# A change to a kernel

A Trainium2 kernel in raw Bass. Each change is traced through the code before it is run; then its result is given, and at the end why.

## The inputs

From the reference program:

~~~python
kernel_name = 'mk_metaformer_d1_conv_nhwc128_r4_08de2f'
~~~

The reference program's inputs, by name, type and shape:

~~~text
x: float32 [16, 56, 56, 32]
L0_conv_w_qkv: float32 [32, 96]
L0_conv_b_qkv: float32 [96]
L0_conv_w_proj: float32 [32, 32]
L0_conv_b_proj: float32 [32]
L0_conv_rel_table: float32 [169, 4]
L0_ffn_router_w: float32 [32, 8]
L0_ffn_router_b: float32 [8]
L0_ffn_expert_w: float32 [8, 32, 32]
L0_ffn_expert_b: float32 [8, 32]
~~~

## The kernel

This version passes the check below. Parts that the changes do not touch are left out, as marked.

~~~python
from contextlib import ExitStack
import numpy as np
import concourse.bass as bass
from concourse import mybir
F32 = mybir.dt.float32
F32R = mybir.dt.float32r
BF16 = mybir.dt.bfloat16
ALU = mybir.AluOpType
ACT = mybir.ActivationFunctionType
AX = mybir.AxisListType.X
IMAGES, SIDE, C = 16, 56, 32
WS, SHIFT, HEADS = 7, 3, 4
D = C // HEADS
SCALE = float(D) ** -0.5
N = WS * WS
E = 8
UNITS = 16
ROWS = 2 * SIDE
A = 4
Q = 16
TOK = A * WS
COLS = Q * N
# ... lines 23 to 28 left out
LN1_EPS, LN2_EPS = 1e-6, 1e-5
# ... lines 30 to 36 left out
MIX_PRODUCTS = (5, 9, 13, 16)
TOP2_STEPS = 22
# ... lines 39 to 42 left out
LATE = ("wt", "mix", "mix_drain", "final", "store")
SIDE_TASKS = {
# ... lines 45 to 52 left out
    (2, 0): [("mix", 9), ("mix_drain", 0), ("mix", 10), ("place", 0), ("x2t", 0), ("mix", 11)],
    (2, 1): [],
    (2, 2): [("norm1_square", 0), ("qk", 3), ("x2t", 1), ("mix", 12)],
    (2, 3): [("norm1_scale", 0), ("router", 0), ("top2", 0), ("kmask", 1)],
    (3, 0): [("mix", 13), ("top2", 1), ("mix", 14), ("replicate", 0), ("top2", 2), ("v", 0), ("mix", 15), ("top2_exp", 0)],
    (3, 1): [("v", 1), ("top2", 3), ("place", 1), ("mix", 16)],
    (3, 2): [("top2", 4), ("mix_drain", 1), ("ob", 0), ("final", 0), ("top2", 5)],
    (3, 3): [("ot", 0), ("final", 1), ("top2", 6), ("store", 0), ("top2", 7), ("ob", 1)],
}
PRE_NAMES = (("xt", 0), ("xt", 1), ("qk", 0), ("qk", 1), ("qk", 2), ("qk", 3), ("v", 0), ("v", 1), ("ob", 0), ("ob", 1))
TOKEN_NAMES = (("y", 0), ("y", 1), ("x2t", 0), ("x2t", 1), ("router", 0))
SHARED_BANK = {"xt": ("pre", 0), "qk": ("pre", 2), "v": ("pre", 6), "ob": ("pre", 8), "ot": ("ot", 0),
               "y": ("token", 0), "x2t": ("token", 2), "router": ("token", 4)}
SUM_STARTS = {5: 0, 13: 1}
ON_ACC = {("ot", 1), ("xt", 1), ("qk", 0), ("y", 1), ("ot", 0), ("ob", 0), ("router", 0), ("x2t", 1)}
# ... lines 68 to 71 left out
                yield name, i
            elif name == "mix" and i in SUM_STARTS:
                yield "sum", SUM_STARTS[i]
BANK_ORDER = list(bank_order())
def on_acc(name, i):
    return name == "sum" or (name, i) in ON_ACC
PROLOGUE = (
    (0, "load"), (0, "norm1_center"), (0, "norm1_square"), (0, "norm1_scale"), (0, "xt"), (0, "xt"), (0, "prepare"),
# ... lines 80 to 87 stand in the diff
    def __init__(self, n, slab, par, number=None):
        self.n, self.slab, self.par = n, slab, par
        self.number = number
    def has_before(self, back):
        return self.number is None or self.number >= back
    def has_after(self):
        return self.number is None or self.number < UNITS - 1
    def after(self):
        return Unit(self.n + 1, None, None)
    def before(self, back):
        return Unit(self.n - back, None, None)
    def moved(self, by):
        if self.number is None:
            return Unit(self.n + by, None, None)
        return fixed(self.n + by) if 0 <= self.n + by < UNITS else None
def fixed(n):
    return Unit(n, n // 2, n % 2, n)
def macro_step(older, post, att, ahead, next_unit):
    def side(place):
        for name, i in SIDE_TASKS.get(place, ()):
            unit = (next_unit if name in NORM1 else ahead if name in PRE_ORDER else
                    older if name in LATE else att if (name, i) == ("ot", 0) else post)
            if unit is not None:
                yield name, unit, i
    for g in range(GROUPS):
        yield "scores", att, g
        yield from side((g, 0))
        unit, k = (att, g + 1) if g + 1 < GROUPS else (ahead, 0)
        if unit is not None:
# ... lines 117 to 120 left out
        if unit is not None:
            yield "shift", unit, k
        yield from side((g, 3))
def program(eng):
    unit = [fixed(n) for n in range(UNITS)] + [None, None]
# ... lines 126 to 128 left out
        seen.append((n, name))
        yield name, unit[n], k
    yield from macro_step(None, None, *unit[0:3])
    yield from macro_step(None, *unit[0:4])
    yield from macro_step(*unit[0:5])
    yield from macro_step(*unit[1:6])
    for n in range(2, UNITS - 2):
        yield from macro_step(*unit[n:n + 5])
# ... lines 137 to 142 stand in the diff
        for _ in range(count):
            if chains[chain]:
                yield chains[chain].pop(0)
    for chain in chains:
        yield from chain
def shape_constants():
    jj, ii = np.arange(N) // WS, np.arange(N) % WS
    late = lambda t: (t >= WS - SHIFT).astype(int)
# ... lines 151 to 163 left out
    for part in range(3):
        for a in range(A):
            for e in range(E):
# ... lines 167 to 169 left out
    rank = np.tile(np.arange(E, 0, -1, dtype=np.float32), (128, 1))
# ... lines 171 to 179 left out
def side_by_side(parts, cols):
    whole = np.zeros((128, sum(cols.values())), np.float32)
# ... lines 182 to 213 left out
def metaformer_block(nc, x, weights, rel_table, consts, consts_bf16, out):
    with ExitStack() as ctx:
        def sb(name, shape, dt=F32):
            return ctx.enter_context(nc.sbuf_tensor(name, shape, dt))
        def bank(name):
            return ctx.enter_context(nc.psum_tensor(name, [128, 512], F32))
# ... lines 220 to 223 left out
        for tile, cols in ((weight_tile, WEIGHT_COLS), (const_tile, CONST_COLS), (const_bf16_tile, CONST_BF16_COLS)):
# ... lines 225 to 250 left out
        minus_half, minus_1_c, plus_1_c, eps1, eps2 = (
            sb(n, [ROWS, TOK]) for n in ("minus_half", "minus_1_c", "plus_1_c", "eps1", "eps2"))
# ... lines 253 to 273 left out
        x2 = [sb(f"x2_{i}", [ROWS, A, WS, C]) for i in range(2)]
        xo = sb("xo", [ROWS, A, WS, C])
        xc2 = sb("xc2", [ROWS, WS, A, C])
        st2 = sb("st2", [ROWS, 5, TOK])
        x2t = sb("x2t", [128, COLS])
        logits, pick1, pick2 = (sb(n, [ROWS, TOK, E]) for n in ("logits", "pick1", "pick2"))
        tmp, mixw, mix_rest = (sb(n, [ROWS, TOK, E]) for n in ("tmp", "mixw", "mix_rest"))
        top = sb("top", [ROWS, 8, TOK])
        w_parts = sb("w_parts", [ROWS, WS, 3, A * E], BF16)
        wt = sb("wt", [96, COLS], BF16)
        x4 = [sb(f"x4_{i}", [128, A, COLS]) for i in range(2)]
        zt = sb("zt", [128, A, HALF])
        ps_win = ctx.enter_context(nc.psum_tensor("ps_win", [128, A, 512], F32))
        ps_pv, ps_shared, ps_acc, ps_weight = bank("ps_pv"), bank("ps_shared"), bank("ps_acc"), bank("ps_weight")
        per_unit = {
# ... lines 289 to 297 left out
            "scores_filled": GROUPS, "probs_ready": GROUPS, "pv_done": GROUPS, "pv_drained": GROUPS,
            "sums_inverted": GROUPS, "o_ready": GROUPS,
            "ot_filled": 2, "ot_drained": 2, "sum_drained": 2,
            "token_filled": TOKEN_FILLS, "token_drained": TOKEN_FILLS,
            "weight_filled": WEIGHT_FILLS, "weight_drained": WEIGHT_FILLS,
            "top2_step": TOP2_STEPS, "gap_exp": 1, "x4_first": 16 * A, "x4_ready": 16 * 3, "mixed": 4,
        }
        def sem(name):
            return ctx.enter_context(nc.semaphore(name))
# ... lines 307 to 318 left out
        sum2 = sem("sum2")
        mean2 = sem("mean2")
        centered2 = sem("centered2")
        squared2 = sem("squared2")
        sqsum2 = sem("sqsum2")
        meansq2 = sem("meansq2")
        var2 = sem("var2")
        rstd2 = sem("rstd2")
        normed2 = sem("normed2")
# ... lines 328 to 340 left out
        pv_drained = sem("pv_drained")
# ... lines 342 to 346 left out
        token_filled = sem("token_filled")
        token_drained = sem("token_drained")
        weight_filled = sem("weight_filled")
        weight_drained = sem("weight_drained")
# ... lines 351 to 364 left out
        def upto(name, unit, i=None):
            k = per_unit[name]
            return unit.n * k + (k if i is None else i + 1)
        def over(s, n):
            return s.unsqueeze(2).to_broadcast([s.shape[0], s.shape[1], n])
        def pieces(dram, tile, unit):
            view = tile.rearrange("p j k c -> p (j k) c")
            for b in range(2):
                for r0, r1 in ROW_CUTS:
                    for c0, c1 in COL_CUTS:
                        h = (r0 + SHIFT) % SIDE
                        w = (TOK * unit.par + c0 + SHIFT) % SIDE
                        yield (view[SIDE * b + r0:SIDE * b + r1, c0:c1, :],
                               dram[unit.slab * 2 + b, h:h + r1 - r0, w:w + c1 - c0, :])
        def rel_loads():
            line = (2 * WS - 1) * HEADS
            for g in range(2):
                for mj in range(WS):
                    row = PAD * g + mj * WS
                    yield (rel_raw[row:row + WS, :, :, :].rearrange("p i j h -> p i (j h)"),
                           bass.AP(rel_table.tensor, rel_table.offset + mj * HEADS, [[line, WS], [line, WS], [1, WS * HEADS]]))
        rel_list = list(rel_loads())
        def shared_bank(name, i):
            return ps_acc if on_acc(name, i) else ps_shared
        def ot_bank(u, i):
            return ps_shared if u.number == UNITS - 1 and i else shared_bank("ot", i)
        def pre_bank(v, fill):
# ... lines 392 to 402 stand in the diff
            return shared_bank(*TOKEN_NAMES[fill])
        block = ctx.enter_context(nc.Block())
        @block.sync
        def _(sp):
            def load(v, _):
                if v.has_before(1):
                    sp.wait_ge(centered1, upto("centered1", v.before(1)))
                    sp.wait_ge(x_kept_ready, upto("x_kept_ready", v.before(1)))
                for tile, dram in pieces(x, xin, v):
                    sp.dma_start(tile, dram).then_inc(x_loaded, 16)
            def replicate(w, _):
                sp.wait_ge(token_drained, upto("token_drained", w, 3))
                if w.has_before(2):
                    sp.wait_ge(mixed, upto("mixed", w.before(2)))
                x4p = x4[w.par]
                for a in range(A):
                    sp.dma_start(x4p[0:C, a, :], x2t[C * a:C * a + C, :]).then_inc(x4_first, 16)
                sp.wait_ge(x4_first, upto("x4_first", w))
                for e in range(1, 4):
# ... lines 422 to 428 stand in the diff
            for step, unit, i in program(sp):
                if step == "load":
                    load(unit, i)
                    if unit.number == 0:
                        sp.wait_ge(rel_zeroed, 1)
                        for dst, src in rel_list:
                            sp.dma_start(dst, src).then_inc(rel_loaded, 16)
                elif step == "replicate":
# ... lines 437 to 439 left out
            sp.wait_ge(out_stored, UNITS * per_unit["out_stored"])
        @block.gpsimd
        def _(pool):
            def norm1_center(v, _):
                pool.wait_ge(sum1, upto("sum1", v))
                nc.gpsimd.tensor_tensor(st1[:, 1, :], st1[:, 0, :], minus_1_c[:, :], ALU.mult).then_inc(mean1, 1)
                pool.wait_ge(mean1, upto("mean1", v))
                if v.has_before(1):
                    pool.wait_ge(pre_filled, upto("pre_filled", v.before(1), 1))
                nc.gpsimd.tensor_tensor(
                    xc1[:, :, :, :], xin.rearrange("p j k c -> p k j c"),
                    st1[:, 1, :].rearrange("p (j k) -> p k j", j=A).unsqueeze(3).to_broadcast([ROWS, WS, A, C]),
                    ALU.add).then_inc(centered1, 1)
            def norm1_scale(v, _):
                pool.wait_ge(sqsum1, upto("sqsum1", v))
                nc.gpsimd.tensor_tensor(st1[:, 3, :], st1[:, 2, :], plus_1_c[:, :], ALU.mult).then_inc(meansq1, 1)
                pool.wait_ge(meansq1, upto("meansq1", v))
                nc.gpsimd.tensor_tensor(st1[:, 3, :], st1[:, 3, :], eps1[:, :], ALU.add).then_inc(var1, 1)
                pool.wait_ge(var1, upto("var1", v))
                nc.gpsimd.tensor_tensor(st1[:, 4, :], st1[:, 3, :], minus_half[:, :], ALU.pow).then_inc(rstd1, 1)
                pool.wait_ge(rstd1, upto("rstd1", v))
                pool.wait_ge(squared1, upto("squared1", v))
                xc = xc1[:, :, :, :].rearrange("p k j c -> p (k j) c")
                nc.gpsimd.tensor_tensor(xc, xc, over(st1[:, 4, :], C), ALU.mult).then_inc(normed1, 1)
            def keep(v, _):
                pool.wait_ge(x_loaded, upto("x_loaded", v))
                if v.number == 0:
                    pool.wait_ge(weights_loaded, 32)
                if v.has_before(2):
                    pool.wait_ge(token_drained, upto("token_drained", v.before(2), 1))
                nc.gpsimd.tensor_tensor(
                    x_kept[v.par].rearrange("p j k c -> p (j k) c"), xin.rearrange("p j k c -> p (j k) c"),
                    proj_bias.unsqueeze(1).to_broadcast([ROWS, TOK, C]), ALU.add).then_inc(x_kept_ready, 1)
            def norm2_center(w, _):
                pool.wait_ge(sum2, upto("sum2", w))
                nc.gpsimd.tensor_tensor(st2[:, 1, :], st2[:, 0, :], minus_1_c[:, :], ALU.mult).then_inc(mean2, 1)
                pool.wait_ge(mean2, upto("mean2", w))
                if w.has_before(1):
                    pool.wait_ge(token_filled, upto("token_filled", w.before(1), 3))
                nc.gpsimd.tensor_tensor(
                    xc2[:, :, :, :], x2[w.par].rearrange("p j k c -> p k j c"),
# ... lines 481 to 486 stand in the diff
                nc.gpsimd.tensor_tensor(st2[:, 3, :], st2[:, 3, :], eps2[:, :], ALU.add).then_inc(var2, 1)
                pool.wait_ge(var2, upto("var2", w))
                nc.gpsimd.tensor_tensor(st2[:, 4, :], st2[:, 3, :], minus_half[:, :], ALU.pow).then_inc(rstd2, 1)
                pool.wait_ge(rstd2, upto("rstd2", w))
                pool.wait_ge(squared2, upto("squared2", w))
                xc = xc2[:, :, :, :].rearrange("p k j c -> p (k j) c")
                nc.gpsimd.tensor_tensor(xc, xc, over(st2[:, 4, :], C), ALU.mult).then_inc(normed2, 1)
            def place(v, i):
                pool.wait_ge(pre_drained, upto("pre_drained", v, 2 + 2 * i))
                if v.has_before(1):
                    pool.wait_ge(scores_filled, upto("scores_filled", v.before(1), 2 * i + 1))
                nc.gpsimd.tensor_tensor(turn[:, 2 * v.par + i:2 * v.par + i + 1], minus_half[0:1, 0:1], minus_half[0:1, 0:1], ALU.add)
                for h in range(HEADS):
                    nc.gpsimd.tensor_scalar(qbd[i][:, :, h, :], qp[v.par][:, 8 * i:8 * i + 8, :], head_rows[:, h:h + 1], 1.0,
                                            ALU.mult, ALU.mult).then_inc(q_placed, 1)
            def pv(u, g):
                pool.wait_ge(pv_drained, upto("pv_drained", u, g))
                pool.wait_ge(pre_drained, upto("pre_drained", u))
                o = on[:, g, :, :].rearrange("p k r -> p (k r)")
                nc.gpsimd.tensor_tensor(o, o, obs[u.par][:, g, :, :, :, :].rearrange("p k a h d -> p (k a h d)"),
                                        ALU.add).then_inc(o_ready, 1)
            at = [0]
            def link(ins, w):
                ins.then_inc(top2_step, 1)
                pool.wait_ge(top2_step, upto("top2_step", w, at[0]))
                at[0] += 1
            def top2(w, i):
                tt = nc.gpsimd.tensor_tensor
                if i == 5:
                    at[0] = PROBS_STEP
                    pool.wait_ge(top2_step, upto("top2_step", w, PROBS_STEP - 1))
                    link(tt(pick1[:, :, :], pick1[:, :, :], over(top[:, 5, :], E), ALU.mult), w)
                    link(tt(pick2[:, :, :], pick2[:, :, :], over(top[:, 4, :], E), ALU.mult), w)
                    link(tt(mixw[:, :, :], pick1[:, :, :], pick2[:, :, :], ALU.add), w)
                    return
                parts = [w_parts[:, :, k, :] for k in range(3)]
                view = lambda t: t[:, :, :].rearrange("p (k j) e -> p k (j e)", j=A)
                whole, rest = view(mixw), view(mix_rest)
                if i == 6:
                    if w.has_before(1):
                        pool.wait_ge(weight_filled, upto("weight_filled", w.before(1), 0))
                    link(tt(parts[0], view(pick1), view(pick2), ALU.add), w)
                    link(tt(rest, whole, parts[0], ALU.subtract), w)
                else:
                    link(tt(parts[1], whole, parts[0], ALU.subtract), w)
                    link(tt(parts[2], rest, parts[1], ALU.subtract), w)
                    assert at[0] == TOP2_STEPS, at[0]
            for tile, value in ((minus_half, -0.5), (minus_1_c, -1.0 / C), (plus_1_c, 1.0 / C), (eps1, LN1_EPS),
                                (eps2, LN2_EPS)):
                nc.gpsimd.memset(tile[:, :], value)
            for i in range(2):
                nc.gpsimd.memset(ms[i][:, :, :], 0.0).then_inc(zeroed_pool, 1)
            pool.wait_ge(zeroed_pool, 2)
            for step, unit, i in program(pool):
                if step == "norm1_center":
                    norm1_center(unit, i)
                elif step == "keep":
# ... lines 544 to 550 stand in the diff
                elif step == "pv":
                    pv(unit, i)
                elif step == "place":
# ... lines 554 to 560 stand in the diff
            def norm1_square(v, _):
                if v.has_before(3):
                    act.wait_ge(sqsum2, upto("sqsum2", v.before(3)))
                else:
                    if v.has_before(1):
                        act.wait_ge(sqsum1, upto("sqsum1", v.before(1)))
                act.wait_ge(centered1, upto("centered1", v))
                nc.scalar.activation(sq[:, :, :, :], xc1[:, :, :, :], ACT.Square).then_inc(squared1, 1)
            def norm2_square(w, _):
                if w.number is None or w.number + 2 < UNITS:
                    act.wait_ge(sqsum1, upto("sqsum1", Unit(w.n + 2, None, None)))
                else:
                    act.wait_ge(sqsum2, upto("sqsum2", w.before(1)))
                act.wait_ge(centered2, upto("centered2", w))
                nc.scalar.activation(sq[:, :, :, :], xc2[:, :, :, :], ACT.Square).then_inc(squared2, 1)
            def xt_drain(v, i):
                act.wait_ge(pre_filled, upto("pre_filled", v, i))
                k0, k1 = (0, 4) if i == 0 else (4, 7)
                if i == 0:
                    if v.has_before(1):
                        act.wait_ge(pre_filled, upto("pre_filled", v.before(1), 7))
                nc.scalar.copy(xt[:, :, k0:k1, :].rearrange("p q k i -> p k q i"),
                                    pre_bank(v, i)[:, 0:(k1 - k0) * ROWS].rearrange("p (k q i) -> p k q i", q=Q, i=WS)).then_inc(pre_drained, 1)
            def qk_drain(v, i):
                act.wait_ge(pre_filled, upto("pre_filled", v, 2 + i))
                src = pre_bank(v, 2 + i)[:, 0:HALF].rearrange("p (q n) -> p q n", n=N)
                half = slice(8 * (i // 2), 8 * (i // 2) + 8)
                if v.has_before(2):
                    act.wait_ge(max_filled, upto("max_filled", v.before(2)))
# ... lines 590 to 593 left out
                if v.has_before(2):
                    act.wait_ge(scores_filled, upto("scores_filled", v.before(2)))
                nc.scalar.activation(kp[v.par][:, half, :], src, ACT.Identity, bias=biases[:, 1:2]).then_inc(pre_drained, 1)
            def kmask(v, i):
                act.wait_ge(pre_drained, upto("pre_drained", v, 3 + 2 * i))
                if v.has_before(1):
                    act.wait_ge(max_filled, upto("max_filled", v.before(1), 2 * i + 1))
# ... lines 601 to 604 left out
            def v_drain(v, i):
                act.wait_ge(pre_filled, upto("pre_filled", v, 6 + i))
                if v.has_before(2):
                    act.wait_ge(pv_done, upto("pv_done", v.before(2)))
# ... lines 609 to 616 left out
            def ob_drain(v, i):
                act.wait_ge(pre_filled, upto("pre_filled", v, 8 + i))
                if v.has_before(2):
                    act.wait_ge(o_ready, upto("o_ready", v.before(2)))
# ... lines 621 to 625 left out
            def ot_drain(u, i):
                act.wait_ge(ot_filled, upto("ot_filled", u, i))
                if u.has_before(1):
                    act.wait_ge(token_filled, upto("token_filled", u.before(1), 1))
                nc.scalar.copy(
                    ot[:, :, 56 * i:56 * i + 56].rearrange("p k (r j) -> p r k j", j=WS),
                    ot_bank(u, i)[:, :].rearrange("p (r m) -> p r m", m=PAD)[:, :, 0:N].rearrange(
                        "p r (k j) -> p r k j", j=WS)).then_inc(ot_drained, 1)
            def shift_drain(u, g):
# ... lines 635 to 637 left out
                elif u.has_before(1):
                    act.wait_ge(scores_filled, upto("scores_filled", u.before(1), g + 2))
                nc.scalar.copy(mr[g % 2].rearrange("p h k n -> p (h k n)"),
                               ps_win[:, 0, 0:256].bitcast(BF16)).then_inc(shift_rows_ready, 1)
            def exponentials(u, g):
# ... lines 643 to 645 left out
                elif u.has_before(1):
                    act.wait_ge(pv_done, upto("pv_done", u.before(1), g + 2))
                nc.scalar.activation(pt[g % 2].rearrange("p a x h n -> p a (x h n)"), ps_win[:, :, 0:2 * HN],
                                     ACT.Exp).then_inc(probs_ready, 1)
            def x2t_drain(w, i):
                act.wait_ge(token_filled, upto("token_filled", w, 2 + i))
                if i == 0:
                    if w.has_before(1):
                        act.wait_ge(x4_first, upto("x4_first", w.before(1)))
                c0, c1 = (0, 4 * ROWS) if i == 0 else (4 * ROWS, COLS)
                nc.scalar.copy(x2t[:, c0:c1], token_bank(w, 2 + i)[:, 0:c1 - c0]).then_inc(token_drained, 1)
            def top2_exp(w, _):
                act.wait_ge(top2_step, upto("top2_step", w, GAP_STEP))
# ... lines 659 to 665 stand in the diff
                    if w.has_before(1):
                        act.wait_ge(weight_filled, upto("weight_filled", w.before(1)))
                nc.scalar.copy(ym[:, :, :].rearrange("p k r -> p (k r)")[:, HALF * half:HALF * half + HALF],
                                    ps_acc[:, 0:HALF]).then_inc(sum_drained, 1)
            def store(w, _):
                act.wait_ge(weight_drained, upto("weight_drained", w))
                for tile, dram in list(pieces(out, xo, w))[1::2]:
                    act.dma_start(dram, tile).then_inc(out_stored, 16)
# ... lines 674 to 676 left out
            for step, unit, i in program(act):
# ... lines 678 to 681 left out
                elif step == "prepare" and unit.number == 0:
# ... lines 683 to 699 left out
                elif step == "x2t":
# ... lines 701 to 703 left out
                elif step == "wt":
# ... lines 705 to 707 left out
                elif step == "store" and unit.number == UNITS - 1:
                    store(unit, i)
        @block.vector
        def _(dve):
            def norm1_center(v, _):
                dve.wait_ge(x_loaded, upto("x_loaded", v))
                if v.has_before(1):
                    dve.wait_ge(centered1, upto("centered1", v.before(1)))
                nc.vector.tensor_reduce(st1[:, 0, :], xin.rearrange("p j k c -> p (j k) c"), AX, ALU.add).then_inc(sum1, 1)
            def norm1_scale(v, _):
                dve.wait_ge(squared1, upto("squared1", v))
                if v.has_before(1):
                    dve.wait_ge(normed1, upto("normed1", v.before(1)))
                nc.vector.tensor_reduce(st1[:, 2, :], sq[:, :, :, :].rearrange("p k j c -> p (k j) c"), AX, ALU.add).then_inc(sqsum1, 1)
            def norm2_center(w, _):
                dve.wait_ge(token_drained, upto("token_drained", w, 1))
# ... lines 724 to 734 stand in the diff
                    mx[g % 2].rearrange("n a x h -> n a (x h)"),
                    ps_win[:, :, 0:8 * N].rearrange("n a (k m) -> n a k m", m=N), AX, ALU.max).then_inc(max_taken, 1)
                m = mx[g % 2].rearrange("n a x h -> n (a x) h")
                hi, lo = (ms[g % 2].rearrange("n h (w f) -> n w f h", w=2 * A)[:, :, k, :] for k in range(2))
                dve.wait_ge(max_taken, upto("max_taken", u, g))
                if u.number == 0 and g < 2:
                    dve.wait_ge(zeroed_pool, 2)
                if g >= 2:
                    dve.wait_ge(shift_turned, upto("shift_turned", u, g - 2))
                else:
                    if u.has_before(1):
                        dve.wait_ge(shift_turned, upto("shift_turned", u.before(1), g + 2))
                nc.vector.tensor_scalar(hi, m, -1.0, None, ALU.mult).then_inc(shift_rounded, 1)
                dve.wait_ge(shift_rounded, upto("shift_rounded", u, g))
                nc.vector.scalar_tensor_tensor(out=lo, in0=m, scalar=-1.0, in1=hi, op0=ALU.mult,
                                                    op1=ALU.subtract).then_inc(shift_split, 1)
            def pv(u, g):
                dve.wait_ge(pv_done, upto("pv_done", u, g))
                sums = ps_pv[:, 0:16 * SLOT].rearrange("p (r d) -> p r d", d=SLOT)
                nc.vector.reciprocal(rz[g % 2][:, :, :], sums[:, :, 2 * D:SLOT]).then_inc(sums_inverted, 1)
                dve.wait_ge(sums_inverted, upto("sums_inverted", u, g))
                if u.has_before(1):
                    dve.wait_ge(ot_filled, upto("ot_filled", u.before(1), g // 2))
                nc.vector.tensor_tensor(
                    on[:, g, :, :].rearrange("p a (r d) -> p r a d", d=D),
                    sums[:, :, 0:2 * D].rearrange("p r (a d) -> p r a d", a=2),
                    rz[g % 2][:, :, :].unsqueeze(3).to_broadcast([128, 16, 2, D]), ALU.mult).then_inc(pv_drained, 1)
            def residual(w, i):
                dve.wait_ge(token_filled, upto("token_filled", w, i))
# ... lines 764 to 766 left out
                if i == 0:
                    if w.has_before(2):
                        dve.wait_ge(weight_drained, upto("weight_drained", w.before(2)))
                nc.vector.tensor_tensor(
                    x2[w.par][:, :, k0:k1, :].rearrange("p j k c -> p k j c"),
                    token_bank(w, i)[0:ROWS, 0:(k1 - k0) * 128].rearrange("p (k j c) -> p k j c", j=A, c=C),
                    x_kept[w.par][:, :, k0:k1, :].rearrange("p j k c -> p k j c"), ALU.add).then_inc(token_drained, 1)
            def router(w, _):
                dve.wait_ge(token_filled, upto("token_filled", w, 4))
                nc.vector.tensor_tensor(
                    logits[:, :, :], token_bank(w, 4)[0:ROWS, 0:TOK * E].rearrange("p (t e) -> p t e", e=E),
                    rb[:, :].unsqueeze(1).to_broadcast([ROWS, TOK, E]), ALU.add).then_inc(token_drained, 1)
            at = [0]
            def link(ins, w):
                ins.then_inc(top2_step, 1)
                dve.wait_ge(top2_step, upto("top2_step", w, at[0]))
                at[0] += 1
            def at_largest(w, vals, m):
                link(nc.vector.tensor_reduce(top[:, m, :], vals, AX, ALU.max), w)
                link(nc.vector.tensor_tensor(tmp[:, :, :], vals, over(top[:, m, :], E), ALU.is_equal), w)
                link(nc.vector.tensor_tensor(tmp[:, :, :], tmp[:, :, :],
                                             rank[:, :].unsqueeze(1).to_broadcast([ROWS, TOK, E]), ALU.mult), w)
            def first_of_them(w, r, pick):
                link(nc.vector.tensor_reduce(top[:, r, :], tmp[:, :, :], AX, ALU.max), w)
                link(nc.vector.tensor_tensor(pick, tmp[:, :, :], over(top[:, r, :], E), ALU.is_equal), w)
            def top2(w, i):
                tt, V = nc.vector.tensor_tensor, nc.vector
                if i == 0:
                    at[0] = 0
                    dve.wait_ge(token_drained, upto("token_drained", w, 4))
                    if w.has_before(1):
                        dve.wait_ge(top2_step, upto("top2_step", w.before(1)))
                    at_largest(w, logits[:, :, :], 0)
                elif i == 1:
                    first_of_them(w, 7, pick1[:, :, :])
                    link(V.scalar_tensor_tensor(out=logits[:, :, :], in0=pick1[:, :, :], scalar=BELOW_ALL,
                                                in1=logits[:, :, :], op0=ALU.mult, op1=ALU.add), w)
                elif i == 2:
                    at_largest(w, logits[:, :, :], 1)
                    if w.has_before(1):
                        dve.wait_ge(gap_exp, upto("gap_exp", w.before(1)))
                    assert at[0] == GAP_STEP
# ... lines 809 to 820 stand in the diff
                half, eh, a = i // E, i // A % 2, i % A
                dve.wait_ge(weight_filled, upto("weight_filled", w, 1 + i))
                if i == 0:
                    dve.wait_ge(x4_ready, upto("x4_ready", w))
                if eh == 0 and half:
                    dve.wait_ge(mixed, upto("mixed", w, 0))
                elif eh == 0:
                    if w.has_before(1):
                        dve.wait_ge(mixed, upto("mixed", w.before(1), 2))
                tokens = x4[w.par][:, a, HALF * half:HALF * half + HALF]
                nc.vector.tensor_tensor(tokens if eh else zt[:, a, :], weight_bank(w, 1 + i)[:, 0:HALF], tokens,
                                        ALU.mult).then_inc(weight_drained, 1)
            def final(w, i):
                dve.wait_ge(weight_filled, upto("weight_filled", w, 17 + i))
                k0, k1 = (0, 4) if i == 0 else (4, 7)
                if i == 0 and w.has_before(1):
                    dve.wait_ge(out_stored, upto("out_stored", w.before(1)))
                tokens = x2[w.par][:, :, k0:k1, :].rearrange("p j k c -> p k j c")
                nc.vector.tensor_tensor(
                    xo[:, :, k0:k1, :].rearrange("p j k c -> p k j c"), weight_bank(w, 17 + i)[0:ROWS, 0:(k1 - k0) * 128].rearrange("p (k j c) -> p k j c", j=A, c=C),
                    tokens, ALU.add).then_inc(weight_drained, 1)
            V = nc.vector
# ... lines 843 to 852 left out
            def prepare():
# ... lines 854 to 871 left out
                for h in range(HEADS):
                    for kind in range(4):
                        ins = V.tensor_tensor(
# ... lines 875 to 881 left out
            V.memset(ps_pv[:, :], 1.0)
            for a in range(A):
                V.memset(ps_win[:, a, :], 0.0)
# ... lines 885 to 887 left out
            for step, unit, i in program(dve):
# ... lines 889 to 892 left out
                elif step == "norm2_center":
                    norm2_center(unit, i)
                elif step == "norm2_scale":
                    norm2_scale(unit, i)
                elif step == "prepare" and unit.number == 0:
                    prepare()
                elif step == "place" and unit.number == 0 and i == 0:
                    V.memset(vb[1][:, :, :, :, :], 0.0).then_inc(odd_v_zeroed, 1)
                    dve.wait_ge(odd_v_zeroed, 1)
                    ones(vb[1]).then_inc(odd_v_zeroed, 1)
                elif step == "maximum":
                    maximum(unit, i)
                elif step == "pv":
                    pv(unit, i)
                elif step == "back":
# ... lines 908 to 914 stand in the diff
                elif step == "final":
                    final(unit, i)
        @block.tensor
# ... lines 918 to 924 stand in the diff
                for back in range(1, 2 * len(BANK_ORDER)):
                    lap, k = divmod(at - back, len(BANK_ORDER))
                    other, j = BANK_ORDER[k]
                    if on_acc(other, j) != on_acc(name, i):
                        continue
                    w = u.moved(lap - later(name, i) + later(other, j))
                    if w is None:
                        continue
# ... lines 933 to 936 left out
                    drained = {"pre": pre_drained, "ot": ot_drained, "token": token_drained}[kind]
                    if kind == "pre" and w.number == 0:
# ... lines 939 to 942 left out
            def tail_banks_free():
                pe.wait_ge(ot_drained, upto("ot_drained", fixed(UNITS - 1), 0))
                pe.wait_ge(token_drained, upto("token_drained", fixed(UNITS - 2)))
            def token_free(name, w, i):
                if w.number != UNITS - 1:
# ... lines 948 to 952 left out
                else:
                    pe.wait_ge(token_drained, upto("token_drained", w, 3 if name == "router" else 1))
            def pre_free(v, i, fill):
                if v.number == 0:
                    if fill >= 2:
                        pe.wait_ge(pre_drained, upto("pre_drained", v, fill - 2))
# ... lines 959 to 999 left out
            def max_scores(u, g):
                if g:
                    pe.wait_ge(probs_ready, upto("probs_ready", u, g - 1))
                elif u.has_before(1):
                    pe.wait_ge(probs_ready, upto("probs_ready", u.before(1)))
# ... lines 1005 to 1039 left out
            def pv(u, g):
                pe.wait_ge(probs_ready, upto("probs_ready", u, g))
                if g:
                    pe.wait_ge(pv_drained, upto("pv_drained", u, g - 1))
                elif u.has_before(1):
                    pe.wait_ge(pv_drained, upto("pv_drained", u.before(1)))
                for a in range(A):
                    for h in range(HEADS):
                        c0 = (HEADS * a + h) * SLOT
                        for x in range(2):
                            ins = mm(ps_pv[PAD * x:PAD * x + N, c0:c0 + SLOT], pt[g % 2][:, a, x, h, :],
                                     vb[u.par][:, 2 * g + x, a, h, :], start=True, stop=True)
                ins.then_inc(pv_done, 1)
            def ot_turn(u, i):
                if u.number == UNITS - 1 and i:
# ... lines 1055 to 1063 left out
            def y(w, i):
# ... lines 1065 to 1068 left out
                for k in range(k0, k1):
                    ins = mm(bank[0:ROWS, (k % 4) * 128:(k % 4) * 128 + 128], ot[:, k, :], w_proj_rows,
                             start=True, stop=True)
                ins.then_inc(token_filled, 1)
            def turn_back(bank, i):
                for k in range(*((0, 4) if i == 0 else (4, 7))):
                    ins = nc.tensor.transpose(bank[0:ROWS, (k % 4) * 128:(k % 4) * 128 + 128], ym[:, k, :],
                                              ident[:, :])
# ... lines 1077 to 1083 stand in the diff
                ins.then_inc(token_filled, 1)
            def router(w, _):
                token_free("router", w, 0)
                bank = token_bank(w, 4)
                pe.wait_ge(token_drained, upto("token_drained", w, 3))
                for k in range(WS):
                    ins = mm(bank[0:ROWS, 32 * k:32 * k + 32], x2t[:, ROWS * k:ROWS * k + ROWS],
# ... lines 1091 to 1105 stand in the diff
            def mix(w, i):
                if i < 16:
                    half, eh, a = i // E, i // A % 2, i % A
                    pe.wait_ge(weight_drained, upto("weight_drained", w, max(0, weight_free(w, 1 + i))))
                    mm(weight_bank(w, 1 + i)[:, 0:HALF], weight_sel[:, eh, a, :], wt[:, HALF * half:HALF * half + HALF],
                            start=True, stop=True).then_inc(weight_filled, 1)
                if i not in MIX_PRODUCTS:
                    return
                half, eh = divmod(MIX_PRODUCTS.index(i), 2)
                if eh == 0:
                    if w.number >= UNITS - 2:
                        tail_banks_free()
                    else:
                        bank_free("sum", w, half)
                    if half:
                        pe.wait_ge(sum_drained, upto("sum_drained", w, 0))
                    elif w.has_before(1):
                        pe.wait_ge(sum_drained, upto("sum_drained", w.before(1)))
                    for k in range(3):
                        mm(ps_acc[:, 0:HALF], eb[:, k, :], wt[:, HALF * half:HALF * half + HALF],
                           start=(k == 0), stop=False, skip_group_check=True)
                pe.wait_ge(weight_drained, upto("weight_drained", w, E * half + A * eh + A))
                for a in range(A):
                    tokens = x4[w.par][:, a, HALF * half:HALF * half + HALF] if eh else zt[:, a, :]
# ... lines 1130 to 1132 left out
            def final(w, i):
                pe.wait_ge(sum_drained, upto("sum_drained", w))
                pe.wait_ge(weight_drained, upto("weight_drained", w, weight_free(w, 17 + i)))
                turn_back(weight_bank(w, 17 + i), i).then_inc(weight_filled, 1)
# ... lines 1137 to 1191 left out
~~~

## The check

Each version is built for the chip and then run in the instruction-level simulator with its race detector on. The run must end, and the outputs must be finite and agree with the reference within bounds. A version can fail by a data race, a semaphore race, a deadlock, NaN or inf, wrong values, a read of memory that it has not written, or a refusal by the build. The simulator fills memory that was never written with NaN and refuses most reads of bytes that still belong to an earlier tile. The race detector takes semaphore waits and drains, with what follows from them, as order. Queue order serves between TensorE's matmuls and transposes, except in the row-tile case below; on another engine it does not order a compute instruction's write after an earlier compute instruction's read, whatever the distance. It also counts as data races, when nothing orders them, two engines on one PSUM bank and 32-partition quadrant, reads included; two matmuls from different row tiles of one tiling mode into one bank and quadrant; and two Pool instructions in which different Q7 cores both read or both write the same 16 partitions, the cores being counted from each operand's start partition. A wait on an engine's compute instruction covers its earlier compute instructions. Most reads of SBUF or PSUM bytes last written under another tensor's name are refused, padding included.

## Change 1, to the kernel above

~~~diff
--- before.py
+++ after.py
@@ -80,8 +80,8 @@
     (0, "keep"), (0, "qk"), (0, "qk"), (1, "load"), (0, "kmask"), (0, "place"), (0, "qk"), (0, "qk"),
     (1, "norm1_center"), (0, "place"), (1, "norm1_square"), (0, "maximum"), (0, "v"), (0, "v"), (0, "ob"),
     (0, "shift"), (1, "norm1_scale"), (0, "ob"), (0, "kmask"))
-TAIL = ((1, 4), (0, 1), (1, 2), (0, 2), (1, 1), (0, 3), (1, 1), (0, 11), (1, 2), (0, 1), (1, 2), (0, 1), (1, 2),
-        (0, 2), (1, 3), (0, 2), (2, 1), (1, 1), (2, 4), (1, 1), (2, 12), (1, 1), (2, 4), (1, 1), (2, 3))
+TAIL = ((1, 4), (0, 1), (1, 2), (0, 2), (1, 1), (0, 3), (1, 1), (0, 11), (1, 4), (0, 1), (1, 2), (0, 1), (1, 2),
+        (0, 1), (1, 7), (0, 3))
 def later(name, i):
     return -2 if name == "sum" else 1 if name in PRE_ORDER else 0 if (name, i) == ("ot", 0) else -1
 class Unit:
@@ -137,6 +137,8 @@
     tasks = [task for place in sorted(SIDE_TASKS) for task in SIDE_TASKS[place]]
     late = [task for task in tasks if task[0] in LATE]
     rest = [task for task in tasks if task[0] not in NORM1 + PRE_ORDER + LATE and task != ("ot", 0)]
+    for half in range(2):
+        rest.insert(rest.index(("x2t", half)), ("norm2_apply", half))
     chains = [[(name, unit[UNITS - 2], i) for name, i in late], [(name, unit[UNITS - 1], i) for name, i in rest],
               [(name, unit[UNITS - 1], i) for name, i in late]]
     for chain, count in TAIL:
@@ -392,11 +394,14 @@
             if v.number == 0:
                 return ps_weight if fill % 2 else ps_shared
             return shared_bank(*PRE_NAMES[fill])
+        def weight_banks(w):
+            return 5 if w.number == UNITS - 1 else 3 if w.number == UNITS - 2 else 1
         def weight_bank(w, fill):
-            spare = w.number is not None and w.number >= UNITS - 2
-            return (ps_weight, ps_win[:, 1, :], ps_win[:, 2, :])[fill % 3 if spare else 0]
+            if w.number == UNITS - 1:
+                return (ps_pv, ps_win[:, 1, :], ps_win[:, 3, :], ps_weight, ps_win[:, 2, :])[fill % 5]
+            return (ps_weight, ps_win[:, 1, :], ps_win[:, 2, :])[fill % weight_banks(w)]
         def weight_free(w, fill):
-            return fill - 3 if w.number is not None and w.number >= UNITS - 2 else fill - 1
+            return fill - weight_banks(w)
         def token_bank(w, fill):
             if w.number == UNITS - 1:
                 return ps_win[:, 3, :] if fill in (1, 3) else ps_shared
@@ -422,7 +427,7 @@
                     sp.dma_start(x4p[C * e:C * e + C, :, :].rearrange("p a t -> p (a t)"),
                                  x4p[0:C, :, :].rearrange("p a t -> p (a t)")).then_inc(x4_ready, 16)
             def store(w, _):
-                sp.wait_ge(weight_drained, upto("weight_drained", w))
+                sp.wait_ge(weight_drained, upto("weight_drained", w) + (1 if w.number == UNITS - 2 else 0))
                 share = list(pieces(out, xo, w))
                 for tile, dram in share[::2] if w.number == UNITS - 1 else share:
                     sp.dma_start(dram, tile).then_inc(out_stored, 16)
@@ -481,6 +486,12 @@
                     st2[:, 1, :].rearrange("p (j k) -> p k j", j=A).unsqueeze(3).to_broadcast([ROWS, WS, A, C]),
                     ALU.add).then_inc(centered2, 1)
             def norm2_scale(w, _):
+                if w.number == UNITS - 1:
+                    pool.wait_ge(var2, upto("var2", w))
+                    for cols in (slice(0, 4 * A), slice(4 * A, TOK)):
+                        nc.gpsimd.tensor_tensor(st2[:, 4, cols], st2[:, 3, cols], minus_half[:, cols],
+                                                ALU.pow).then_inc(rstd2, 1)
+                    return
                 pool.wait_ge(sqsum2, upto("sqsum2", w))
                 nc.gpsimd.tensor_tensor(st2[:, 3, :], st2[:, 2, :], plus_1_c[:, :], ALU.mult).then_inc(meansq2, 1)
                 pool.wait_ge(meansq2, upto("meansq2", w))
@@ -544,7 +555,7 @@
                     keep(unit, i)
                 elif step == "norm1_scale":
                     norm1_scale(unit, i)
-                elif step == "norm2_center":
+                elif step == "norm2_center" and unit.number != UNITS - 1:
                     norm2_center(unit, i)
                 elif step == "norm2_scale":
                     norm2_scale(unit, i)
@@ -554,7 +565,7 @@
                     if unit.number == 0 and i == 0:
                         pool.wait_ge(consts_loaded, 16)
                     place(unit, i)
-                elif step == "top2" and i >= 5:
+                elif step == "top2" and i >= 5 and unit.number != UNITS - 1:
                     top2(unit, i)
         @block.scalar
         def _(act):
@@ -659,7 +670,7 @@
                 nc.scalar.activation(top[:, 3, :], top[:, 2, :], ACT.Exp).then_inc(gap_exp, 1)
             def wt_drain(w, _):
                 act.wait_ge(weight_filled, upto("weight_filled", w, 0))
-                nc.scalar.copy(wt[:, :], ps_weight[0:96, 0:COLS // 2].bitcast(BF16)).then_inc(weight_drained, 1)
+                nc.scalar.copy(wt[:, :], weight_bank(w, 0)[0:96, 0:COLS // 2].bitcast(BF16)).then_inc(weight_drained, 1)
             def mix_drain(w, half):
                 act.wait_ge(mixed, upto("mixed", w, 2 * half + 1))
                 if half == 0:
@@ -724,11 +735,28 @@
                 if w.has_before(1):
                     dve.wait_ge(centered2, upto("centered2", w.before(1)))
                 nc.vector.tensor_reduce(st2[:, 0, :], x2[w.par].rearrange("p j k c -> p (j k) c"), AX, ALU.add).then_inc(sum2, 1)
+                if w.number == UNITS - 1:
+                    dve.wait_ge(sum2, upto("sum2", w))
+                    nc.vector.tensor_scalar(st2[:, 1, :], st2[:, 0, :], -1.0 / C, None, ALU.mult).then_inc(mean2, 1)
+                    dve.wait_ge(mean2, upto("mean2", w))
+                    dve.wait_ge(token_filled, upto("token_filled", w.before(1), 3))
+                    nc.vector.tensor_tensor(
+                        xc2[:, :, :, :], x2[w.par].rearrange("p j k c -> p k j c"),
+                        st2[:, 1, :].rearrange("p (j k) -> p k j", j=A).unsqueeze(3).to_broadcast([ROWS, WS, A, C]),
+                        ALU.add).then_inc(centered2, 1)
             def norm2_scale(w, _):
                 dve.wait_ge(squared2, upto("squared2", w))
                 if w.has_before(1):
                     dve.wait_ge(normed2, upto("normed2", w.before(1)))
                 nc.vector.tensor_reduce(st2[:, 2, :], sq[:, :, :, :].rearrange("p k j c -> p (k j) c"), AX, ALU.add).then_inc(sqsum2, 1)
+                if w.number == UNITS - 1:
+                    dve.wait_ge(sqsum2, upto("sqsum2", w))
+                    nc.vector.tensor_scalar(st2[:, 3, :], st2[:, 2, :], 1.0 / C, LN2_EPS, ALU.mult, ALU.add).then_inc(var2, 1)
+            def norm2_apply(w, half):
+                dve.wait_ge(rstd2, upto("rstd2", w) + half)
+                cols = slice(4 * A, TOK) if half else slice(0, 4 * A)
+                xc = xc2[:, :, :, :].rearrange("p k j c -> p (k j) c")[:, cols, :]
+                nc.vector.tensor_tensor(xc, xc, over(st2[:, 4, cols], C), ALU.mult).then_inc(normed2, 1)
             def maximum(u, g):
                 dve.wait_ge(max_filled, upto("max_filled", u, g))
                 nc.vector.tensor_reduce(
@@ -809,12 +837,28 @@
                     link(tt(top[:, 2, :], top[:, 1, :], top[:, 0, :], ALU.subtract), w)
                 elif i == 3:
                     first_of_them(w, 6, pick2[:, :, :])
-                else:
+                elif i == 4:
                     dve.wait_ge(gap_exp, upto("gap_exp", w))
                     link(V.tensor_scalar(top[:, 4, :], top[:, 3, :], 1.0, None, ALU.add), w)
                     link(V.reciprocal(top[:, 5, :], top[:, 4, :]), w)
                     link(tt(top[:, 4, :], top[:, 3, :], top[:, 5, :], ALU.mult), w)
                     assert at[0] == PROBS_STEP
+                elif i == 5:
+                    link(tt(pick1[:, :, :], pick1[:, :, :], over(top[:, 5, :], E), ALU.mult), w)
+                    link(tt(pick2[:, :, :], pick2[:, :, :], over(top[:, 4, :], E), ALU.mult), w)
+                    link(tt(mixw[:, :, :], pick1[:, :, :], pick2[:, :, :], ALU.add), w)
+                else:
+                    parts = [w_parts[:, :, k, :] for k in range(3)]
+                    view = lambda t: t[:, :, :].rearrange("p (k j) e -> p k (j e)", j=A)
+                    whole, rest = view(mixw), view(mix_rest)
+                    if i == 6:
+                        dve.wait_ge(weight_filled, upto("weight_filled", w.before(1), 0))
+                        link(tt(parts[0], view(pick1), view(pick2), ALU.add), w)
+                        link(tt(rest, whole, parts[0], ALU.subtract), w)
+                    else:
+                        link(tt(parts[1], whole, parts[0], ALU.subtract), w)
+                        link(tt(parts[2], rest, parts[1], ALU.subtract), w)
+                        assert at[0] == TOP2_STEPS, at[0]
             def mix(w, i):
                 if i == 16:
                     return
@@ -908,7 +952,9 @@
                     residual(unit, i)
                 elif step == "router":
                     router(unit, i)
-                elif step == "top2" and i < 5:
+                elif step == "norm2_apply":
+                    norm2_apply(unit, i)
+                elif step == "top2" and (i < 5 or unit.number == UNITS - 1):
                     top2(unit, i)
                 elif step == "mix":
                     mix(unit, i)
@@ -918,7 +964,7 @@
         def _(pe):
             mm = nc.tensor.matmul
             def keep_awake():
-                for _ in range(24):
+                for _ in range(15):
                     mm(ps_win[:, 0, :], identb, const_bf16_tile[:, 0:512], start=True, stop=True)
             def bank_free(name, u, i):
                 at = BANK_ORDER.index((name, i))
@@ -1077,7 +1123,7 @@
                 return ins
             def x2t_turn(w, i):
                 token_free("x2t", w, i)
-                pe.wait_ge(normed2, upto("normed2", w))
+                pe.wait_ge(normed2, upto("normed2", w) + (i if w.number == UNITS - 1 else 0))
                 for k in range(*((0, 4) if i == 0 else (4, 7))):
                     ins = nc.tensor.transpose(token_bank(w, 2 + i)[:, (k % 4) * ROWS:(k % 4) * ROWS + ROWS],
                                               xc2[:, k, :, :].rearrange("p j c -> p (j c)"), ident[0:ROWS, 0:ROWS])
@@ -1091,15 +1137,17 @@
                              wr[:, :, :].rearrange("p a e -> p (a e)"), start=True, stop=True)
                 ins.then_inc(token_filled, 1)
             def wt_turn(w, _):
-                if w.has_before(1):
-                    pe.wait_ge(weight_drained, upto("weight_drained", w.before(1)))
                 if w.number is not None and w.number >= UNITS - 2:
                     pe.wait_ge(probs_ready, UNITS * per_unit["probs_ready"])
                 if w.number == UNITS - 1:
                     keep_awake()
+                    pe.wait_ge(pv_drained, upto("pv_drained", w))
+                    pe.wait_ge(token_drained, upto("token_drained", w))
+                elif w.has_before(1):
+                    pe.wait_ge(weight_drained, upto("weight_drained", w.before(1)))
                 pe.wait_ge(top2_step, upto("top2_step", w))
                 for k in range(WS):
-                    ins = nc.tensor.transpose(ps_weight[0:96, :].bitcast(BF16)[:, ROWS * k:ROWS * k + ROWS],
+                    ins = nc.tensor.transpose(weight_bank(w, 0)[0:96, :].bitcast(BF16)[:, ROWS * k:ROWS * k + ROWS],
                                               w_parts[:, k, :, :].rearrange("p t e -> p (t e)"),
                                               identb[0:ROWS, 0:ROWS])
                 ins.then_inc(weight_filled, 1)
~~~

### Trace

1. Hunks in order.
- TAIL is recut: chain 2 leaves it and chain 1 takes 23 tasks.
- `program` inserts `norm2_apply` before each `x2t` of unit 15.
- `weight_bank`/`weight_free`: unit 15 rotates five banks, unit 14 three, all others one.
- SP `store` of unit 14 waits for one more `weight_drained`.
- Pool `norm2_scale` of unit 15 does only the power, in two column pieces.
- Pool drops `norm2_center` and `top2` 5..7 for unit 15.
- ACT `wt_drain` reads `weight_bank(w, 0)`.
- DVE takes mean, centring, variance, apply and `top2` 5..7 for unit 15.
- `keep_awake` goes from 24 to 15 matmuls. `x2t_turn` waits for `normed2` plus i.
- `wt_turn(15)` swaps its `weight_drained` wait for `pv_drained` and `token_drained`.

2. TAIL counts. Chain 0 sums to 1+2+3+11+1+1+1+3 = 23. That equals one wt, 17 mix, two mix_drain, two final and one store. Chain 1 sums to 4+2+1+1+4+2+2+7 = 23, against 21 before, and the two new applies account for the difference. The printed task order puts apply 0, x2t 0, apply 1, x2t 1 in the (1,4) slice, then router and top2 0, then top2 1 and replicate. The last seven are top2 2, exp and top2 3..7. After them come final 0, final 1 and store of unit 14, then all of unit 15's late chain.

3. Can DVE and ACT block each other in this order? DVE top2(15,4) waits for `gap_exp`. ACT reaches `top2_exp` after mix_drain(14,1), which waits for `mixed` from PE mix 16. That waits for `weight_drained` = 266+16+1 = 283, supplied by DVE mix(14,15), which stands earlier on DVE. DVE top2(15,6) waits for `weight_filled` of (14,0), long filled. No cycle.

4. `weight_drained` counts 19 per unit. Unit 14 ends at 285: final 0 and final 1 are the last two, both from DVE. `wt_turn(15)` no longer waits for 285, and unit 15's `top2` finishes on DVE before final(14). So ACT's `wt_drain(15)` increment may arrive before either of those two. Can any wait be met wrongly?
- PE final(14,0) and (14,1) wait for 281 and 282, and mix 16 for 283. All stand before `wt_turn(15)` on PE, so unit 15's wt increment cannot exist yet.
- PE mix(15,0): `max(0, 1-5)` = 0 gives 285+1 = 286. Reaching it takes all three late increments, whatever their order.
- mix(15,1..4) also ask for 286. Mix 5 (fill 6) asks for 287, mix 0's drain. Mix 15 (fill 16) has index 11 and asks for 297, the drain of fill 11.
- SP store(14) asks for 285+1 = 286, so it cannot pass with a final missing. Increment 287 needs PE past 286.
- The unit 15 stores on SP and ACT ask for 304, the whole count.
The early increment is harmless on every printed wait.

5. Does store(14)'s extra increment create a cycle? It needs wt_drain(15), which needs wt_turn(15), which needs `pv_drained`, `token_drained`, `top2_step` and probabilities, none of them from store(14). SP's replicate(15) stands before this store in the chain. DVE final(15,0), which waits for `out_stored` of unit 14, comes later. No cycle.

6. Banks of unit 15: fill 0 ps_pv, 1 win 1, 2 win 3, 3 ps_weight, 4 win 2, 5 ps_pv. Fill 0 needs ps_pv free: `pe.wait_ge(pv_drained, upto("pv_drained", w))` covers the last DVE reads of it. Unit 14 may still have win 2 (fill 17) and ps_weight (fill 18) being read by DVE, but fills 1 and up sit behind 286. Win 3 held token fills 1 and 3 of unit 15, and `token_drained` upto(15) = 80 is waited for. Fill 5 re-enters ps_pv with 286 reached, so ACT's read is over. Finals use 17%5 = 2 (win 3) and 18%5 = 3 (ps_weight), with waits on indices 12 and 13, the previous fills of those banks. The Trainium skill's PSUM page asks for guarding by bank and quadrant; these waits do that.

7. Bytes in ps_pv: 7 transposes of 112 bf16 columns make 784, equal to 392 fp32 words, and `COLS // 2` = 392. Each piece starts even and has even length, so transposed pairs fill aligned words. ACT reads partitions 0:96, which the transposes wrote. Later matmuls there use `start=True`.

8. `wt` itself: is it overwritten while unit 14's mix matmuls read it? ACT waits for `weight_filled` of (15,0), incremented on PE after those matmuls. Closed.

9. `keep_awake` writes win 0 after `probs_ready` of all units. Fewer repeats change only time.

10. DVE centring for unit 15. `st2[:,0]` and `st2[:,1]` were last read by Pool for unit 14; DVE first waits for `centered2` of 14, which is Pool's later instruction. `mean2` and `sum2` are waited for before use. xc2 has earlier readers: PE x2t(14), behind `token_filled` of (14,3). That transpose itself waited for `normed2`(14), which follows `squared2`(14). All old accesses are ordered. Unit 14's x2t tasks run in the last macro step, so this wait does not stall DVE for ever.

11. Variance. DVE waits for `normed2` of 14 before reducing; Pool's reads of `st2[:,3]` and `st2[:,4]` for unit 14 precede that. DVE then waits for `sqsum2`, writes `st2[:,3]` and increments `var2` to 16. Pool waits for 16, so its rewrite of `st2[:,4]` is ordered after its own unit 14 read through `normed2`. The two power pieces are on disjoint columns, with identical start partitions, so the Q7 cores keep to their own partitions. The GPSIMD page's warning about a different core's writes does not apply.

12. Apply. `rstd2` goes 15 → 16 → 17, and DVE waits for 16 then 17. The view is "(k j)": columns 0..15 are k 0..3, columns 16..27 are k 4..6. These match x2t's ranges. In-place writing follows ACT's Square, because DVE already waited for `squared2`(15). `normed2` reaches 16 then 17; x2t asks for 16+i. PE may read k 0..3 while DVE writes k 4..6, which are disjoint bytes. Pool no longer multiplies in this unit, so nothing is scaled twice.

13. Numbers: mult by 1/C then add eps in one `tensor_scalar` equals the old two steps. Mean with `-1.0 / C` is the same product. Operands are SBUF fp32 with at most three free dims, which DVE accepts.

14. `top2` on DVE: steps 3+3+4+2+3 = 15 = PROBS_STEP, then 3+2+2 = 22 = TOP2_STEPS. Each `link` waits for its own increment. Pool's unit 14 steps on mixw, mix_rest and w_parts are covered by `top2_step` upto(14) at i == 0. w_parts also waits for `weight_filled`(14,0), the transpose that read it. Pool's branch excludes unit 15, so the steps are not duplicated.

15. Unit 14's `wt_turn` keeps its wait on 13 through the `elif`, and `wt_drain` there reads fill 0 % 3 = ps_weight, where `wt_turn` writes. For units with number None, `fill % 1` = 0 and `fill - 1` reproduce the old code. The dispatch lines of ACT and PE are partly left out; the printed ones are `elif` by name, so nothing shown reacts to `norm2_apply` outside DVE.

16. Weighing: no fault follows from the printed lines. The riskiest access is the early `wt_turn(15)`/`wt_drain(15)` through ps_pv, with its out-of-order `weight_drained` increment. It is closed by `pv_drained`, by the 286 in `mix` and by the `+ (1 if ...)` in `store`. The forecast is a pass, with some doubt left for omitted lines.

Verdict before the run: it passes the check (chance of passing: 87 in 100).

### Result

The version passed the check.

## Why change 1 passed

A near version deadlocked:

~~~text
DeadlockException: Deadlock detected!
simulate(): machine quiescent with 32 timeline(s) still parked — deadlock:
  core 0 I-14582: parked on SemWait { wait: SyncWait { sync_type: semaphore, id: 144, ant_name: Some("top2_step"), wait_mode: sem_ge_imm, wait_value: Some(352), wait_reg: None }, receive_overhead_ns: 29 }
  core 0 I-14678: parked on SemWait { wait: SyncWait { sync_type: semaphore, id: 96, ant_name: Some("barrier_Pool_Activation_PE_DVE_SP_gather"), wait_mode: sem_ge_imm, wait_value: Some(4), wait_reg: None }, receive_overhead_ns: 8 }
[cut]
~~~

From that version to this one (the hunks that bear on the fault; 3 others are left out):

~~~diff
--- before.py
+++ after.py
@@ -82,5 +82,5 @@
     (0, "shift"), (1, "norm1_scale"), (0, "ob"), (0, "kmask"))
 TAIL = ((1, 4), (0, 1), (1, 2), (0, 2), (1, 1), (0, 3), (1, 1), (0, 11), (1, 4), (0, 1), (1, 2), (0, 1), (1, 2),
-        (0, 2), (1, 3), (0, 2), (2, 1), (1, 1), (2, 4), (1, 1), (2, 12), (1, 1), (2, 4), (1, 1), (2, 3))
+        (0, 1), (1, 7), (0, 3))
 def later(name, i):
     return -2 if name == "sum" else 1 if name in PRE_ORDER else 0 if (name, i) == ("ot", 0) else -1
@@ -426,5 +428,5 @@
                                  x4p[0:C, :, :].rearrange("p a t -> p (a t)")).then_inc(x4_ready, 16)
             def store(w, _):
-                sp.wait_ge(weight_drained, upto("weight_drained", w))
+                sp.wait_ge(weight_drained, upto("weight_drained", w) + (1 if w.number == UNITS - 2 else 0))
                 share = list(pieces(out, xo, w))
                 for tile, dram in share[::2] if w.number == UNITS - 1 else share:
@@ -1142,9 +1144,9 @@
                     pe.wait_ge(pv_drained, upto("pv_drained", w))
                     pe.wait_ge(token_drained, upto("token_drained", w))
-                if w.has_before(1):
+                elif w.has_before(1):
                     pe.wait_ge(weight_drained, upto("weight_drained", w.before(1)))
                 pe.wait_ge(top2_step, upto("top2_step", w))
                 for k in range(WS):
-                    ins = nc.tensor.transpose(ps_weight[0:96, :].bitcast(BF16)[:, ROWS * k:ROWS * k + ROWS],
+                    ins = nc.tensor.transpose(weight_bank(w, 0)[0:96, :].bitcast(BF16)[:, ROWS * k:ROWS * k + ROWS],
                                               w_parts[:, k, :, :].rearrange("p t e -> p (t e)"),
                                               identb[0:ROWS, 0:ROWS])
~~~

The easiest break is the task order on DVE. This change moves `top2` 5..7 of unit 15 from Pool to DVE, so they must precede every unit 15 `mix` there. PE's `wt_turn` waits `top2_step` for 16·22 = 352, and DVE's first `mix` waits for a fill that PE makes only afterwards.

The near version kept `(2, 1), (1, 1), (2, 4)` in TAIL. Nineteen of chain 1's 23 tasks were done, so `top2` 4..7 remained. DVE ran `top2` 4, reaching 330+15 = 345, then met `mix` 0 and waited for `weight_filled` 287, with steps 5..7 behind it. The message's wait for 352 is likely PE's; the parked DVE wait is not in the printed part. The original kernel had the same tail shape, but Pool ran 5..7 and was not blocked by DVE's `mix`.

Here `(1, 7), (0, 3)` finishes `top2` before chain 2 starts. The rule comes from the code: each engine issues its tasks in `program` order.

The new tail puts unit 14's finals after `top2`, and `wt_turn(15)` no longer waits for 285. Unit 15's first drain can therefore arrive before a final's, and 285 could be reached with one final missing. The `+ (1 if w.number == UNITS - 2 else 0)` makes `store` wait for 286.

On a chip. No chip run of this version is shown, and a pass in the simulator leaves that open.

The trace in hindsight. The forecast was right. Steps 2 and 3 decided it: 16 tasks of chain 1 precede the last slice, whose seven end with `top2` 7, so all of `top2` precedes unit 15's `mix`. Step 3 tested ACT and unit 14's waits but did not name the PE/DVE cycle over 352 that the old tail would give; step 2's order excludes it. Step 4 closed the early increment correctly: 281, 282, 283, 286, 287, 297 and 304 recount. Step 15 rested partly on left-out dispatch lines, and the pass settles that doubt for the simulator.

To carry over. When work moves from one engine's queue to another's, walk the receiving engine's program order and check that no earlier task there waits, through a third engine, on the moved work. When an older wait is dropped, recount every shared-semaphore threshold that its increment could now fill early.
